# A change to a kernel

A Trainium2 kernel in raw Bass for eight cores. Each change is traced through the code before it is run; then its result is given, and at the end why.

## The inputs

From the reference program:

~~~python
kernel_name = 'mk_recurrent_d1_jaxref_1024_2a0748'
def setup_inputs(seed: int = 0):
    np.random.seed(seed)
    _w = jnp.asarray
    def _L0_attn_setup():
        import math
        import jax, jax.numpy as jnp
        import numpy as np
        NUM_HEADS = 8
        ATTN_STD = np.array([1.0, 2.0, 4.0, 8.0, 1.0, 2.0, 4.0, 8.0], dtype=np.float32)
        ATTN_OFFSET = np.array([-1.0, -2.0, -4.0, -8.0, -1.0, -2.0, -4.0, -8.0], dtype=np.float32)
        def _gaussian_attn_weights(qlen, dtype):
            stds = jnp.asarray(ATTN_STD, dtype=dtype)[:, None, None]
            offs = jnp.asarray(ATTN_OFFSET, dtype=dtype)[:, None, None]
            q = jnp.arange(qlen, dtype=dtype)[None, :, None]
            k = jnp.arange(qlen, dtype=dtype)[None, None, :]
            dist = k - q - offs
            inv_norm = 1.0 / (stds * math.sqrt(2.0 * math.pi))
            return inv_norm * jnp.exp(-0.5 * (dist / stds) ** 2)
        key = jax.random.key(seed)
        k1, k2, k3 = jax.random.split(key, 3)
        B, L, D = (2, 2048, 1024)
        values = jax.random.normal(k1, (B, L, D), dtype=jnp.float32)
        input_weights = 0.02 * jax.random.normal(k2, (D, D), dtype=jnp.float32)
        output_weight = 0.02 * jax.random.normal(k3, (D, D), dtype=jnp.float32)
        return {'values': values, 'input_weights': input_weights, 'output_weight': output_weight}
    _L0_attn_in = _L0_attn_setup()
    def _L0_ffn_setup():
        import jax, jax.numpy as jnp
        import numpy as np
        NUM_EXPERTS = 8
        HIDDEN = 1024
        FFN = 4096
        BATCH = 2
        SEQ = 2048
        key = jax.random.key(seed)
        k_x, k_g, k_u, k_d = jax.random.split(key, 4)
        scale_in = 1.0 / np.sqrt(HIDDEN)
        scale_mid = 1.0 / np.sqrt(FFN)
        return {'hidden_states': jax.random.normal(k_x, (BATCH, SEQ, HIDDEN), dtype=jnp.float32), 'Wg': jax.random.normal(k_g, (NUM_EXPERTS, HIDDEN, FFN), dtype=jnp.float32) * scale_in, 'Wu': jax.random.normal(k_u, (NUM_EXPERTS, HIDDEN, FFN), dtype=jnp.float32) * scale_in, 'Wd': jax.random.normal(k_d, (NUM_EXPERTS, FFN, HIDDEN), dtype=jnp.float32) * scale_mid}
    _L0_ffn_in = _L0_ffn_setup()
    _d = {
        "L0_attn_values": _L0_attn_in["values"],
        "L0_attn_input_weights": _L0_attn_in["input_weights"],
        "L0_attn_output_weight": _L0_attn_in["output_weight"],
        "L0_ffn_Wg": _L0_ffn_in["Wg"],
        "L0_ffn_Wu": _L0_ffn_in["Wu"],
        "L0_ffn_Wd": _L0_ffn_in["Wd"],
    }
    _x0 = _d["L0_attn_values"]
    _d["L0_attn_values"] = jax.random.normal(jax.random.fold_in(jax.random.key(seed), 1), (2, 8192, 1024), dtype=_x0.dtype)
    del _x0
    return _d
~~~

## The kernel

This version passes the check below.

~~~python
import numpy as np
from contextlib import ExitStack
import concourse.bass as bass
import concourse.mybir as mybir
from concourse.bass_utils import run_bass_kernel_spmd
F32 = mybir.dt.float32
F16 = mybir.dt.float16
BF16 = mybir.dt.bfloat16
I32 = mybir.dt.int32
AF = mybir.ActivationFunctionType
ALU = mybir.AluOpType
D = 1024
JC = 8
F = 4096
E = 8
R = 2048
HALO = 128
NT = (R + 2 * HALO) // 128
NM = R // 128
QB = 4
NH = 8
NS = 4
LO = [14, 28, 54, 108]
HI = [144, 160, 190, 252]
PW = [LO[s] + HI[s] for s in range(NS)]
PO = [sum(PW[:s]) for s in range(NS)]
A11, A12, A22, S1, S2, S3, S4 = range(7)
B11, B21, B22, T3, T1, T2, T4 = range(7)
PRODUCTS = [("a", A11, B11, True), ("c", S3, T3, True), ("a", S2, T2, False), ("b", A12, B21, True),
            ("a", S1, T1, False), ("c", A22, T4, False), ("a", S4, B22, False)]
GPC = 4
NP = 2
NG = E * F // 256
NQ = NG // GPC
LAST = NP * NG + 2 * NP * NQ - 1
NGU = 4
NHS = GPC + 1
UNITS = []
for _c in range(NP * NQ):
    UNITS.append(("U", _c // NQ, _c % NQ, 0))
    if _c:
        UNITS += [("D", (_c - 1) // NQ, (_c - 1) % NQ, _j) for _j in range(2)]
    UNITS += [("U", _c // NQ, _c % NQ, _g) for _g in range(1, GPC)]
UNITS += [("D", NP - 1, NQ - 1, _j) for _j in range(2)]
AT = {_u: _k for _k, _u in enumerate(UNITS)}
N_U, N_AF, N_PL = [0], [0], [0]
for _u in UNITS:
    N_U.append(N_U[-1] + (_u[0] == "U"))
    N_AF.append(N_AF[-1] + (1 if _u[0] == "U" else 2))
    N_PL.append(N_PL[-1] + (3 if _u[0] == "U" else 6))
FINALS = []
_k = AT["D", 0, NQ - 1, 1]
for _f, (_after, _who) in enumerate([(_k, "V"), (_k, "V"), (_k + 1, "V"), (_k + 1, "G"),
                                     (_k + 2, "G"), (_k + 3, "G"), (_k + 4, "V"), (_k + 4, "G")]):
    FINALS.append((0, 2 * (_f // 4) + _f % 2 + 4 * (_f % 4 // 2), AT["D", 0, NQ - 1, _f // 4], _after, _who))
_k = AT["D", NP - 1, NQ - 1, 1]
for _f, _who in enumerate(["VG", "VG", "VG", "VG", "VG", "VP", "VP", "VP"]):
    FINALS.append((1, 2 * (_f // 4) + _f % 2 + 4 * (_f % 4 // 2), AT["D", 1, NQ - 1, _f // 4], _k, _who))
F1 = 8
STORED = [0, 1, 2, 3, 4, 5, 6, 7, 8, 9, 10, 13, 11, 14, 12, 15]
N_FV = [2 * sum("V" in t[4] for t in FINALS[:_f + 1]) for _f in range(16)]
N_FG = [2 * sum("G" in t[4] for t in FINALS[:_f + 1]) for _f in range(16)]
V_ORDER = [("T", 0), ("T", 1), ("V", 0, 0, 0), ("T", 2), ("V", 1, 0, 0), ("T", 3), ("V", 2, 0, 0), ("V", 3, 0, 0)]
V_ORDER += [("V", _i, 0, 1) for _i in range(4)] + [("T", 4)] + [("V", _i, 1, None) for _i in range(4)]
V_ORDER += [("T", 5)]
for _i in range(4, NT):
    V_ORDER.append(("V", _i, 0, None))
    if _i + 2 < NT:
        V_ORDER.append(("T", _i + 2))
    V_ORDER.append(("V", _i, 1, None))
class Mem:
    pass
def group(unit):
    return unit[1] * NG + unit[2] * GPC + unit[3]
def chunk(unit):
    return unit[1] * NQ + unit[2]
def finals_after(k, who):
    return [f for f, t in enumerate(FINALS) if t[3] == k and who in t[4]]
def att_cols(qb, h, kt):
    s = h % NS
    k0 = 128 * kt - 512 * qb
    a, b = max(0, k0 - LO[s]), min(512, k0 + HI[s])
    return a, b, PO[s] + a - (k0 - LO[s])
def pool_program(nc, m):
    g = nc.gpsimd
    g.memset(m.ident[:, :], 0.0).then_inc(m.s_const, 1)
    g.wait_ge(m.s_const, 1)
    g.affine_select(out=m.ident[:, :], in_=m.ident[:, :], compare_op=ALU.not_equal, fill=1.0, base=0,
                    pattern=[[-1, 128]], channel_multiplier=1).then_inc(m.s_const, 1)
    g.memset(m.eps_c[:, :], 1e-5).then_inc(m.s_const, 1)
    for iq in range(4):
        g.dma_start(m.wiT[:, iq, :, :], m.wi_h[iq]).then_inc(m.s_wi[iq], 16)
    g.iota(m.io_i[:, :], pattern=[[-1, PW[3]]], base=LO[3], channel_multiplier=1).then_inc(m.s_io, 1)
    g.wait_ge(m.s_io, 1)
    g.tensor_copy(m.io_f[:, :], m.io_i[:, :]).then_inc(m.s_io, 1)
    g.wait_ge(m.s_xn, 10)
    g.dma_start(m.woT[:, :, :], m.wo_h[:, :, :]).then_inc(m.s_wo, 16)
    def load_gu(n):
        g.dma_start(m.gu_raw(n), m.wgu_h[n % NG]).then_inc(m.s_gu[n % NGU], 16)
    def load_wd(n):
        for r in (T3, B11, B22, B21):
            g.dma_start(m.wd(r), m.wd_h[n % NQ, r]).then_inc(m.s_wd[r], 16)
    g.wait_ge(m.s_xn, NT)
    g.wait_ge(m.s_tp, NT)
    load_gu(0)
    load_gu(1)
    g.wait_ge(m.s_v, 2 * NT)
    load_wd(0)
    g.wait_ge(m.s_s, NM)
    load_gu(2)
    load_gu(3)
    def final_sums(f):
        ps, t, _, _, who = FINALS[f]
        g.wait_ge(m.s_fl[m.place(f)], 32 * m.uses(f))
        for dh in range(2):
            cols = slice(512 * dh, 512 * (dh + 1))
            y = m.g_sb[:, t, cols]
            if who == "G":
                g.wait_ge(m.s_fs, 2 * f + dh + 1)
                g.tensor_tensor(y, y, m.sf(f)[:, cols], op=ALU.mult).then_inc(m.s_fx[1], 1)
                g.wait_ge(m.s_fx[1], 2 * sum(u[4] == "G" for u in FINALS[:f]) + dh + 1)
            else:
                g.wait_ge(m.s_fv, N_FV[f] - 1 + dh)
            g.tensor_tensor(y, y, m.xf(f)[:, cols], op=ALU.add).then_inc(m.s_fg, 1)
    for k, unit in enumerate(UNITS):
        if k == LAST:
            final_sums(F1)
        if unit[0] == "U":
            n = group(unit)
            if n == 2:
                for b in range(4):
                    g.wait_ge(m.s_sst[b], 16 * (NM // 4))
            for i, (blk, tg, tu) in enumerate(((A11, 0, 1), (A22, 2, 3), (S3, 4, 5))):
                g.wait_ge(m.s_sl, 4 * N_U[k] + i + 1)
                g.wait_ge(m.s_c, 6 * k + 2 * i + 2)
                g.tensor_tensor(m.H(blk, n), m.tmp[:, tg, :], m.tmp[:, tu, :], op=ALU.mult).then_inc(m.s_pl, 1)
            if n + NGU < NP * NG:
                g.wait_ge(m.s_pr, 14 * (k + 1))
                load_gu(n + NGU)
        else:
            first = unit[2] == 0
            if first and unit[1]:
                for b in range(2):
                    g.wait_ge(m.s_out[b], 16 * (2 * unit[3] + 2))
            for i, (th, dh) in enumerate(((0, 0), (1, 1), (1, 0))):
                for x in range(2):
                    y = m.g_sb[:, 4 * th + 2 * unit[3] + x, 512 * dh:512 * (dh + 1)]
                    g.wait_ge(m.s_c, 6 * k + 2 * i + x + 1)
                    if first:
                        g.tensor_copy(y, m.tmp[:, 2 * i + x, :]).then_inc(m.s_pl, 1)
                    else:
                        g.tensor_tensor(y, y, m.tmp[:, 2 * i + x, :], op=ALU.add).then_inc(m.s_pl, 1)
            if unit[3] == 1 and chunk(unit) + 1 < NP * NQ:
                g.wait_ge(m.s_pr, 14 * (k + 1))
                load_wd(chunk(unit) + 1)
        for f in finals_after(k, "G"):
            if f != F1:
                final_sums(f)
def sync_program(nc, m):
    s = nc.sync
    for i in range(NT):
        if i >= 4:
            s.wait_ge(m.s_xn, i - 3)
        s.dma_start(m.x_t[:, i % 4, :], m.x_h[128 * i:128 * (i + 1), :]).then_inc(m.s_x[i % 4], 16)
    for t in range(NM):
        s.wait_ge(m.s_se, t + 1)
        s.dma_start(m.s_h[128 * t:128 * (t + 1), :], m.s_st(t)).then_inc(m.s_sst[t % 4], 16)
    def load(f):
        r0 = 1024 * FINALS[f][0] + 128 * FINALS[f][1]
        s.dma_start(m.sf(f), m.s_h[r0:r0 + 128, :]).then_inc(m.s_fl[m.place(f)], 16)
        s.dma_start(m.xf(f), m.x_h[HALO + r0:HALO + r0 + 128, :]).then_inc(m.s_fl[m.place(f)], 16)
    def store(f):
        ps, t, _, _, who = FINALS[f]
        r0 = 1024 * ps + 128 * t
        if "G" in who:
            s.wait_ge(m.s_fg, N_FG[f])
        else:
            s.wait_ge(m.s_fv, N_FV[f])
        s.dma_start(m.out_h[r0:r0 + 128, :], m.g_sb[:, t, :]).then_inc(m.s_out[f % 2], 16)
    for b in range(4):
        s.wait_ge(m.s_sst[b], 16 * (NM // 4))
    s.wait_ge(m.s_pr, 14 * (AT["U", 0, NQ - 1, GPC - 1] + 1))
    load(0)
    load(1)
    for f in range(F1):
        store(f)
        load(f + 2)
    for f in range(F1 + 2, 16):
        s.wait_ge(m.s_pr, 14 * (AT["U", NP - 1, NQ - 1, min(f - F1 - 2, GPC - 1)] + 1))
        load(f)
    for f in STORED[F1:]:
        store(f)
    for b in range(2):
        s.wait_ge(m.s_out[b], 16 * 8)
def act_program(nc, m):
    a = nc.scalar
    def tables():
        a.wait_ge(m.s_io, 2)
        for s in range(NS):
            std = float(2 ** s)
            inv_norm = 1.0 / (std * np.sqrt(2.0 * np.pi))
            o = LO[3] - LO[s]
            if s:
                a.wait_ge(m.s_pt, 3 * s)
            a.activation(m.ptmp[:, 0:PW[s]], m.io_f[:, o:o + PW[s]], AF.Square,
                         bias=1.0, scale=1.0 / std).then_inc(m.s_pt, 1)
            a.wait_ge(m.s_pt, 3 * s + 1)
            a.activation(m.ptmp[:, 0:PW[s]], m.ptmp[:, 0:PW[s]], AF.Exp, scale=-0.5).then_inc(m.s_pt, 1)
            a.wait_ge(m.s_pt, 3 * s + 2)
            a.mul(m.ptab[:, PO[s]:PO[s] + PW[s]], m.ptmp[:, 0:PW[s]], inv_norm).then_inc(m.s_pt, 1)
    def sqrt(i):
        if i == 0:
            a.wait_ge(m.s_const, 3)
        a.wait_ge(m.s_ag, i + 1)
        a.activation(m.st(i)[:, 2:3], m.st(i)[:, 1:2], AF.Sqrt,
                     bias=m.eps_c[:, 0:1], scale=1.0).then_inc(m.s_sq, 1)
    n_sq, v = 0, 0
    for item in V_ORDER:
        if item == ("T", 8):
            tables()
        if item[0] == "T":
            i = item[1]
            while n_sq < min(NT, i + 3):
                sqrt(n_sq)
                n_sq += 1
            a.wait_ge(m.s_tp, i + 1)
            a.activation(m.xT_tile(i), m.bank_16(6 + i % 2).rearrange("p (a f) -> p a f", a=JC),
                         AF.Copy).then_inc(m.s_xT, 1)
        elif item[3] != 0:
            _, i, ih, _ = item
            a.wait_ge(m.s_v, v + 1)
            a.activation(m.vtok(i)[:, 512 * ih:512 * (ih + 1)], m.bank(v % 4), AF.Copy).then_inc(m.s_vt, 1)
            v += 1
    for b in range(0, NH * QB, 2):
        h, qb = b % NH, b // NH
        a.wait_ge(m.s_at, b + 1)
        a.activation(m.attT[:, h, 512 * qb:512 * (qb + 1)], m.bank(b % 4), AF.Copy).then_inc(m.s_ae[0], 1)
    for t in range(NM):
        a.wait_ge(m.s_s, t + 1)
        if t >= 4:
            a.wait_ge(m.s_sst[t % 4], 16 * (t // 4))
        a.activation(m.s_st(t), m.bank(4 + 2 * (t % 2), 1024), AF.Copy).then_inc(m.s_se, 1)
    def final_silu(f, dh):
        ps, t, k, _, who = FINALS[f]
        x, i = t % 2, [[0, None], [2, 1]][t // 4][dh]
        if i is None:
            a.wait_ge(m.s_af, N_AF[k] + x + 1)
        else:
            a.wait_ge(m.s_pl, N_PL[k] + 2 * i + x + 1)
        y = m.g_sb[:, t, 512 * dh:512 * (dh + 1)]
        if f < F1:
            a.activation(y, y, AF.Silu).then_inc(m.s_fs, 1)
            return
        q = 2 * (f - F1) + dh
        if 2 <= q < 4:
            a.wait_ge(m.s_c, 6 * LAST + 2)
        elif 4 <= q < 6:
            a.wait_ge(m.s_c, 6 * LAST + 6)
        elif q >= 6:
            a.wait_ge(m.s_fv, N_FV[F1 - 1] + q - 5)
        a.activation(m.fb(q), y, AF.Silu).then_inc(m.s_fs, 1)
    for k, unit in enumerate(UNITS):
        for i, bank in enumerate((m.a, m.c, m.a)):
            for x in range(2):
                if k:
                    step = i + 1 if UNITS[k - 1][0] == "U" else 2 * i + x + 1
                    a.wait_ge(m.s_pl, N_PL[k - 1] + step)
                    if 2 * i + x == 2 and UNITS[k - 1][0] == "U":
                        a.wait_ge(m.s_af, N_AF[k])
                a.wait_ge(m.s_pr, 14 * k + 2 * i + x + 1)
                a.activation(m.tmp[:, 2 * i + x, :], bank(k, x), AF.Copy).then_inc(m.s_sn, 1)
            if k == LAST and i == 1:
                a.wait_ge(m.s_af, N_AF[k])
                final_silu(F1, 0)
                final_silu(F1, 1)
        if unit[0] == "U":
            for i in range(3):
                a.wait_ge(m.s_c, 6 * k + 2 * i + 1)
                a.activation(m.tmp[:, 2 * i, :], m.tmp[:, 2 * i, :], AF.Silu).then_inc(m.s_sl, 1)
            a.wait_ge(m.s_pr, 14 * k + 13)
            a.wait_ge(m.s_pl, N_PL[k] + 2)
            a.activation(m.tmp[:, 2, :], m.a(k, 0), AF.Silu).then_inc(m.s_sl, 1)
        for f, t in enumerate(FINALS):
            if t[3] == k and f != F1:
                final_silu(f, 0)
                final_silu(f, 1)
def dve_program(nc, m):
    v = nc.vector
    def stats(i):
        v.wait_ge(m.s_x[i % 4], 16 * (i // 4 + 1))
        v.bn_stats(m.st(i)[:, 4:10], m.x_t[:, i % 4, 0:512]).then_inc(m.s_bn, 1)
        v.bn_stats(m.st(i)[:, 10:16], m.x_t[:, i % 4, 512:1024]).then_inc(m.s_bn, 1)
        v.wait_ge(m.s_bn, 2 * i + 2)
        v.bn_aggr(m.st(i)[:, 0:2], m.st(i)[:, 4:16]).then_inc(m.s_ag, 1)
    stats(0)
    for i in range(NT):
        if i + 1 < NT:
            stats(i + 1)
        v.wait_ge(m.s_sq, i + 1)
        v.reciprocal(m.st(i)[:, 3:4], m.st(i)[:, 2:3]).then_inc(m.s_rc, 1)
        v.wait_ge(m.s_rc, i + 1)
        if i >= 2:
            v.wait_ge(m.s_tp, i - 1)
        v.tensor_scalar(m.xn_b[:, i % 2, :], m.x_t[:, i % 4, :], m.st(i)[:, 0:1], m.st(i)[:, 3:4],
                        op0=ALU.subtract, op1=ALU.mult).then_inc(m.s_xn, 1)
    for b in range(1, NH * QB, 2):
        h, qb = b % NH, b // NH
        v.wait_ge(m.s_at, b + 1)
        v.tensor_copy(m.attT[:, h, 512 * qb:512 * (qb + 1)], m.bank(b % 4)).then_inc(m.s_ae[1], 1)
    def x_sum(r, ps):
        a21 = m.xT[:, ps, 0:4, 512:1024]
        if r == S1:
            v.tensor_tensor(m.X(S1, ps), a21, m.X(A22, ps), op=ALU.add).then_inc(m.s_xs, 1)
        elif r == S3:
            v.wait_ge(m.s_xs, 4 * ps + 1)
            v.tensor_tensor(m.X(S3, ps), m.X(A11, ps), a21, op=ALU.subtract).then_inc(m.s_xs, 1)
        elif r == S2:
            v.wait_ge(m.s_xs, 4 * ps + 1)
            v.tensor_tensor(m.X(S2, ps), m.X(S1, ps), m.X(A11, ps), op=ALU.subtract).then_inc(m.s_xs, 1)
        else:
            v.wait_ge(m.s_xs, 4 * ps + 3)
            v.tensor_tensor(m.X(S4, ps), m.X(A12, ps), m.X(S2, ps), op=ALU.subtract).then_inc(m.s_xs, 1)
    def gu_sums(n):
        w = lambda r: m.gu_sb[:, n % NGU, 1024 * r:1024 * (r + 1)]
        v.wait_ge(m.s_gu[n % NGU], 16 * (n // NGU + 1))
        v.tensor_tensor(w(T1), w(T3), w(B11), op=ALU.subtract).then_inc(m.s_cg, 1)
        v.wait_ge(m.s_cg, 4 * n + 1)
        v.tensor_tensor(w(T3), w(B22), w(T3), op=ALU.subtract).then_inc(m.s_cg, 1)
        v.tensor_tensor(w(T2), w(B22), w(T1), op=ALU.subtract).then_inc(m.s_cg, 1)
        v.wait_ge(m.s_cg, 4 * n + 3)
        v.tensor_tensor(w(T4), w(B21), w(T2), op=ALU.subtract).then_inc(m.s_cg, 1)
    def wd_sums(n, half):
        if half == 0:
            for r in (T3, B11, B22, B21):
                v.wait_ge(m.s_wd[r], 16 * (n + 1))
            v.tensor_tensor(m.wd(T1), m.wd(T3), m.wd(B11), op=ALU.subtract).then_inc(m.s_cw, 1)
            v.wait_ge(m.s_cw, 4 * n + 1)
            v.tensor_tensor(m.wd(T3), m.wd(B22), m.wd(T3), op=ALU.subtract).then_inc(m.s_cw, 1)
        else:
            v.tensor_tensor(m.wd(T2), m.wd(B22), m.wd(T1), op=ALU.subtract).then_inc(m.s_cw, 1)
            v.wait_ge(m.s_cw, 4 * n + 3)
            v.tensor_tensor(m.wd(T4), m.wd(B21), m.wd(T2), op=ALU.subtract).then_inc(m.s_cw, 1)
    v.wait_ge(m.s_at, NH * QB)
    for r in (S1, S3, S2, S4):
        x_sum(r, 0)
    gu_sums(0)
    gu_sums(1)
    def final_sums(f):
        ps, t, _, _, who = FINALS[f]
        v.wait_ge(m.s_fl[m.place(f)], 32 * m.uses(f))
        col = [slice(0, 512), slice(512, 1024)]
        y = [m.g_sb[:, t, c] for c in col]
        g = y if f < F1 else [m.fb(2 * (f - F1) + dh) for dh in range(2)]
        n = 2 * sum(u[4] in ("V", "VP") for u in FINALS[:f])
        for dh in range(2):
            v.wait_ge(m.s_fs, 2 * f + dh + 1)
            if who == "VG":
                v.tensor_tensor(y[dh], g[dh], m.sf(f)[:, col[dh]], op=ALU.mult).then_inc(m.s_fv, 1)
            else:
                v.tensor_tensor(g[dh], g[dh], m.sf(f)[:, col[dh]], op=ALU.mult).then_inc(m.s_fx[0], 1)
        if who != "VG":
            for dh in range(2):
                v.wait_ge(m.s_fx[0], n + dh + 1)
                v.tensor_tensor(y[dh], g[dh], m.xf(f)[:, col[dh]], op=ALU.add).then_inc(m.s_fv, 1)
    for k, unit in enumerate(UNITS):
        if k == LAST:
            final_sums(F1)
        turn = unit == ("U", 0, NQ - 1, GPC - 1)
        for i, bank in enumerate((m.b, m.a, m.c)):
            for x in range(2):
                t = m.tmp[:, 2 * i + x, :]
                v.wait_ge(m.s_sn, 6 * k + 2 * i + x + 1)
                v.wait_ge(m.s_pr, 14 * k + 7 + 2 * i + x)
                v.tensor_tensor(t, t, bank(k, x), op=ALU.add).then_inc(m.s_c, 1)
            if turn:
                v.wait_ge(m.s_pr, 14 * k + 10)
                x_sum((S1, S3, S2)[i], 1)
        if turn:
            v.wait_ge(m.s_pr, 14 * (k + 1))
            x_sum(S4, 1)
        if unit[0] == "U":
            n = group(unit)
            if n == 2:
                for b in range(4):
                    v.wait_ge(m.s_sst[b], 16 * (NM // 4))
            nu = N_U[k]
            if k > LAST - 3 and unit[3] >= 2:
                wd_sums(chunk(unit), unit[3] - 2)
            v.wait_ge(m.s_sl, 4 * nu + 4)
            v.wait_ge(m.s_pr, 14 * k + 14)
            v.tensor_tensor(m.H(A12, n), m.tmp[:, 2, :], m.a(k, 1), op=ALU.mult).then_inc(m.s_af, 1)
            v.wait_ge(m.s_pl, N_PL[k] + 3)
            v.tensor_tensor(m.H(S1, n), m.H(S3, n), m.H(A22, n), op=ALU.add).then_inc(m.s_hc, 1)
            v.wait_ge(m.s_hc, 4 * nu + 1)
            v.tensor_tensor(m.H(S3, n), m.H(A11, n), m.H(S3, n), op=ALU.subtract).then_inc(m.s_hc, 1)
            v.tensor_tensor(m.H(S2, n), m.H(S1, n), m.H(A11, n), op=ALU.subtract).then_inc(m.s_hc, 1)
            v.wait_ge(m.s_hc, 4 * nu + 3)
            v.wait_ge(m.s_af, N_AF[k + 1])
            v.tensor_tensor(m.H(S4, n), m.H(A12, n), m.H(S2, n), op=ALU.subtract).then_inc(m.s_hc, 1)
            if n + 2 < NP * NG:
                gu_sums(n + 2)
            if unit[3] >= 2 and k <= LAST - 3:
                wd_sums(chunk(unit), unit[3] - 2)
        else:
            if unit[2] == 0 and unit[1]:
                for b in range(2):
                    v.wait_ge(m.s_out[b], 16 * (2 * unit[3] + 2))
            for x in range(2):
                y = m.g_sb[:, 2 * unit[3] + x, 512:1024]
                v.wait_ge(m.s_pr, 14 * k + 13 + x)
                if unit[2] == 0:
                    v.tensor_copy(y, m.a(k, x)).then_inc(m.s_af, 1)
                else:
                    v.tensor_tensor(y, y, m.a(k, x), op=ALU.add).then_inc(m.s_af, 1)
        for f in finals_after(k, "V"):
            if f != F1:
                final_sums(f)
def pe_program(nc, m):
    p = nc.tensor
    nv = 0
    for item in V_ORDER:
        if item[0] == "T":
            i = item[1]
            if i == 0:
                p.wait_ge(m.s_const, 2)
            p.wait_ge(m.s_xn, i + 1)
            if i >= 2:
                p.wait_ge(m.s_xT, i - 1)
            tb = m.bank_16(6 + i % 2)
            for jc in range(JC):
                inst = p.transpose(tb[:, 128 * jc:128 * (jc + 1)],
                                   m.xn_b[:, i % 2, 128 * jc:128 * (jc + 1)], m.ident[:, :])
            inst.then_inc(m.s_tp, 1)
        else:
            _, i, ih, part = item
            p.wait_ge(m.s_xT, i + 1)
            for iq in (2 * ih, 2 * ih + 1):
                if part in (None, iq - 2 * ih):
                    p.wait_ge(m.s_wi[iq], 16)
            b = i % 4 if part is not None else nv % 4
            if nv >= 4 and part is None:
                p.wait_ge(m.s_vt, nv - 3)
            out = m.bank(b).rearrange("p (q f) -> p q f", q=2)
            for jc in range(JC):
                if part is None:
                    inst = p.matmul(out, m.xT_tile(i)[:, jc, :], m.wiT[:, 2 * ih:2 * ih + 2, jc, :],
                                    start=(jc == 0), stop=(jc == JC - 1))
                else:
                    inst = p.matmul(out[:, part, :], m.xT_tile(i)[:, jc, :], m.wiT[:, 2 * ih + part, jc, :],
                                    start=(jc == 0), stop=(jc == JC - 1), skip_group_check=True)
            if part != 0:
                inst.then_inc(m.s_v, 1)
                nv += 1
    p.wait_ge(m.s_vt, 2 * NT)
    p.wait_ge(m.s_pt, 3 * NS)
    for b in range(NH * QB):
        h, qb = b % NH, b // NH
        if b >= 4:
            p.wait_ge(m.s_ae[b % 2], (b - 4) // 2 + 1)
        kts = range(4 * qb - 1, 4 * qb + 5)
        for kt in kts:
            c0, c1, o = att_cols(qb, h, kt)
            inst = p.matmul(m.bank(b % 4)[:, c0:c1], m.vtok(kt + 1)[:, 128 * h:128 * (h + 1)],
                            m.ptab[:, o:o + c1 - c0], start=(kt == kts[0]), stop=(kt == kts[-1]),
                            skip_group_check=True)
        inst.then_inc(m.s_at, 1)
    p.wait_ge(m.s_wo, 16)
    for t in range(NM):
        if t % 4 == 0:
            p.wait_ge(m.s_ae[0], 4 * (t // 4 + 1))
            p.wait_ge(m.s_ae[1], 4 * (t // 4 + 1))
        if t >= 2:
            p.wait_ge(m.s_se, t - 1)
        for ih in range(2):
            for jc in range(JC):
                inst = p.matmul(m.bank(4 + 2 * (t % 2) + ih), m.attT[:, jc, 128 * t:128 * (t + 1)],
                                m.woT[:, jc, 512 * ih:512 * (ih + 1)],
                                start=(jc == 0), stop=(jc == JC - 1))
        inst.then_inc(m.s_s, 1)
    p.wait_ge(m.s_se, NM)
    for k, unit in enumerate(UNITS):
        if unit[0] == "U":
            p.wait_ge(m.s_cg, 4 * (group(unit) + 1))
        else:
            p.wait_ge(m.s_cw, 4 * (chunk(unit) + 1))
            u = AT["U", unit[1], unit[2], GPC - 1]
        for i, (where, ra, rb, start) in enumerate(PRODUCTS):
            for x in range(2):
                if unit[0] == "U" and ra >= S1:
                    p.wait_ge(m.s_xs, 4 * unit[1] + {S1: 1, S3: 2, S2: 3, S4: 4}[ra])
                elif unit[0] == "D" and ra >= S1:
                    p.wait_ge(m.s_hc, 4 * N_U[u] + {S1: 1, S3: 2, S2: 3, S4: 4}[ra])
                elif unit[0] == "D" and ra == A12:
                    p.wait_ge(m.s_af, N_AF[u + 1])
                elif unit[0] == "D":
                    p.wait_ge(m.s_pl, N_PL[u] + {A11: 1, A22: 2}[ra])
                if i == 0 and k >= 2:
                    if UNITS[k - 2][0] == "D":
                        p.wait_ge(m.s_af, N_AF[k - 2] + x + 1)
                    elif x == 0:
                        p.wait_ge(m.s_sl, 4 * N_U[k - 2] + 4)
                    else:
                        p.wait_ge(m.s_af, N_AF[k - 1])
                elif i == 1 and k:
                    p.wait_ge(m.s_c, 6 * (k - 1) + 5 + x)
                elif i == 2:
                    p.wait_ge(m.s_sn, 6 * k + 1 + x)
                elif i == 3 and k:
                    p.wait_ge(m.s_c, 6 * (k - 1) + 1 + x)
                elif i == 4:
                    p.wait_ge(m.s_sn, 6 * k + 5 + x)
                elif i == 5:
                    p.wait_ge(m.s_sn, 6 * k + 3 + x)
                elif i == 6:
                    p.wait_ge(m.s_c, 6 * k + 3 + x)
                out = (m.a if where == "a" else m.b if where == "b" else m.c)(k, x)
                for kt in range(4):
                    if unit[0] == "U":
                        n = group(unit)
                        lhs = m.gu(n, rb, x, kt)
                        rhs = m.X(ra, unit[1])[:, kt, :]
                    else:
                        j = 2 * unit[3] + x
                        lhs = m.H(ra, GPC * chunk(unit) + kt)[:, 128 * j:128 * (j + 1)]
                        rhs = m.wd(rb)[:, 512 * kt:512 * (kt + 1)]
                    inst = p.matmul(out, lhs, rhs, start=(start and kt == 0), stop=(kt == 3),
                                    skip_group_check=True)
                inst.then_inc(m.s_pr, 1)
def build_program():
    nc = bass.Bass("TRN2", target_bir_lowering=False)
    m = Mem()
    m.x_h = nc.dram_tensor("x", [NT * 128, D], F32, kind="ExternalInput")
    m.wi_h = nc.dram_tensor("wiT", [4, 128, JC, 256], F32, kind="ExternalInput")
    m.wo_h = nc.dram_tensor("woT", [128, JC, D], F32, kind="ExternalInput")
    m.wgu_h = nc.dram_tensor("wgu", [NG, 128, 4 * 1024], F32, kind="ExternalInput")
    m.wd_h = nc.dram_tensor("wd", [NQ, 4, 128, 2048], F32, kind="ExternalInput")
    m.out_h = nc.dram_tensor("out", [R, D], F32, kind="ExternalOutput")
    m.s_h = nc.dram_tensor("s_spill", [R, D], F32, kind="Internal")
    with ExitStack() as es:
        def sbuf(name, shape, dt):
            return es.enter_context(nc.sbuf_tensor(name, shape, dt))
        def sem(name):
            return es.enter_context(nc.semaphore(name))
        m.xT = sbuf("xnT", [128, NP, JC, 1024], F16)
        xs = sbuf("x_sums", [128, 3, 4, 512], F16)
        x_at = {S1: 0, S2: 1, S4: 2}
        def x_op(r, ps):
            if r in x_at:
                return xs[:, x_at[r], :, :]
            k0 = 4 if r in (A12, A22) else 0
            c0 = 0 if r in (A11, A12) else 512
            return m.xT[:, ps, k0:k0 + 4, c0:c0 + 512]
        m.X = x_op
        m.g_sb = sbuf("g_sb", [128, 8, D], F32)
        h_sb = sbuf("h_sb", [128, NHS, 7, 512], BF16)
        m.H = lambda r, n: h_sb[:, n % NHS, r, :]
        wd_sb = sbuf("wd_sb", [128, 7, 2048], BF16)
        m.wd = lambda r: wd_sb[:, r, :]
        m.gu_sb = sbuf("gu_sb", [128, NGU, 7 * 1024], BF16)
        m.gu_raw = lambda n: m.gu_sb[:, n % NGU, 0:4096]
        m.gu = lambda n, r, x, kt: m.gu_sb[:, n % NGU, 1024 * r + 512 * x + 128 * kt:
                                           1024 * r + 512 * x + 128 * kt + 128]
        m.tmp = sbuf("tmp", [128, 6, 512], F32)
        stat = sbuf("stat", [128, 4, 16], F32)
        m.st = lambda i: stat[:, i % 4, :]
        m.ident = sbuf("ident", [128, 128], F16)
        m.eps_c = sbuf("eps_c", [128, 1], F32)
        m.attT = m.g_sb[:, :, :].rearrange("p a b -> p (a b)").bitcast(BF16).rearrange("p (a f) -> p a f", a=JC)
        h_flat = h_sb[:, :, :, :].rearrange("p a b c -> p (a b c)")
        wd_flat = wd_sb[:, :, :].rearrange("p a b -> p (a b)")
        m.wiT = wd_flat[:, 0:8192].rearrange("p (q a f) -> p q a f", q=4, a=JC)
        m.vtok = lambda i: h_flat[:, D * i:D * (i + 1)] if i < 15 else wd_flat[:, 8192 + D * (i - 15):8192 + D * (i - 14)]
        s_st = h_flat[:, 7168:15360].bitcast(F32)
        m.s_st = lambda t: s_st[:, D * (t % 4):D * (t % 4) + D]
        gu_flat = m.gu_sb[:, :, :].rearrange("p a b -> p (a b)")
        m.x_t = gu_flat[:, 0:8192].bitcast(F32).rearrange("p (a f) -> p a f", a=4)
        m.xn_b = gu_flat[:, 8192:10240].bitcast(F16).rearrange("p (a f) -> p a f", a=2)
        m.woT = gu_flat[:, 14336:22528].rearrange("p (a f) -> p a f", a=JC)
        xs_flat = xs[:, :, :, :].rearrange("p a b c -> p (a b c)")
        xTh = xs_flat[:, 0:2048].rearrange("p (a b c) -> p a b c", a=2, b=JC)
        m.ptab = xs_flat[:, 2048:2048 + sum(PW)].bitcast(BF16)
        pt_w = xs_flat[:, 3072:3072 + 6 * PW[3]].bitcast(F32)
        m.io_f, m.ptmp = pt_w[:, 0:PW[3]], pt_w[:, PW[3]:2 * PW[3]]
        m.io_i = pt_w[:, 2 * PW[3]:3 * PW[3]].bitcast(I32)
        m.xT_tile = lambda i: (m.xT[:, (i - 1) // 8, :, 128 * ((i - 1) % 8):128 * ((i - 1) % 8) + 128]
                               if 0 < i < NT - 1 else xTh[:, 0 if i == 0 else 1, :, :])
        fin = m.xT[:, :, :, :].rearrange("p s a b -> p (s a b)").bitcast(F32)
        def final_place(f):
            if f < F1 + 2:
                return f % 2
            return {10: 4, 11: 5, 12: 6, 13: 7, 14: 2, 15: 3}[f]
        def final_at(f, xs01):
            pl = final_place(f)
            if pl < 4:
                return fin[:, 2048 * pl + D * xs01:2048 * pl + D * xs01 + D]
            slot = (NP * NG + pl - 4 - GPC) % NGU
            return m.gu_sb[:, slot, 2048 * xs01:2048 * xs01 + 2048].bitcast(F32)
        m.place = final_place
        m.uses = lambda f: f // 2 + 1 if f < F1 + 2 else 1
        m.sf = lambda f: final_at(f, 0)
        m.xf = lambda f: final_at(f, 1)
        psum = es.enter_context(nc.psum_tensor("psum", [128, 4096], F32))
        psum_16 = psum[:, :].bitcast(F16)
        m.bank = lambda i, w=512: psum[:, 512 * i:512 * i + w]
        m.bank_16 = lambda i: psum_16[:, 1024 * i:1024 * (i + 1)]
        m.a = lambda k, x: m.bank(2 * (k % 2) + x)
        m.b = lambda k, x: m.bank(4 + x)
        m.c = lambda k, x: m.bank(6 + x)
        m.fb = lambda q: m.bank([2 * ((LAST + 1) % 2), 2 * ((LAST + 1) % 2) + 1, 4, 5, 6, 7][q % 6])
        m.s_const, m.s_io, m.s_pt = sem("s_const"), sem("s_io"), sem("s_pt")
        m.s_x = [sem(f"s_x{i}") for i in range(4)]
        m.s_bn, m.s_ag, m.s_sq, m.s_rc = sem("s_bn"), sem("s_ag"), sem("s_sq"), sem("s_rc")
        m.s_xn, m.s_tp, m.s_xT = sem("s_xn"), sem("s_tp"), sem("s_xT")
        m.s_wi, m.s_wo = [sem(f"s_wi{i}") for i in range(4)], sem("s_wo")
        m.s_v, m.s_vt = sem("s_v"), sem("s_vt")
        m.s_at, m.s_ae = sem("s_at"), [sem("s_ae0"), sem("s_ae1")]
        m.s_s, m.s_se = sem("s_s"), sem("s_se")
        m.s_sst = [sem(f"s_sst{i}") for i in range(4)]
        m.s_gu = [sem(f"s_gu{i}") for i in range(NGU)]
        m.s_wd = [sem(f"s_wd{i}") for i in range(4)]
        m.s_xs, m.s_cg, m.s_cw = sem("s_xs"), sem("s_cg"), sem("s_cw")
        m.s_pr = sem("s_pr")
        m.s_sn, m.s_c = sem("s_sn"), sem("s_c")
        m.s_sl, m.s_pl = sem("s_sl"), sem("s_pl")
        m.s_af, m.s_hc = sem("s_af"), sem("s_hc")
        m.s_fs, m.s_fx = sem("s_fs"), [sem("s_fx0"), sem("s_fx1")]
        m.s_fv, m.s_fg = sem("s_fv"), sem("s_fg")
        m.s_fl = [sem(f"s_fl{i}") for i in range(8)]
        m.s_out = [sem("s_out0"), sem("s_out1")]
        pool_program(nc, m)
        sync_program(nc, m)
        act_program(nc, m)
        dve_program(nc, m)
        pe_program(nc, m)
    nc.finalize()
    return nc
def kernel(L0_attn_values, L0_attn_input_weights, L0_attn_output_weight,
           L0_ffn_Wg, L0_ffn_Wu, L0_ffn_Wd):
    x = np.asarray(L0_attn_values, dtype=np.float32)
    wi = np.asarray(L0_attn_input_weights, dtype=np.float32)
    wo = np.asarray(L0_attn_output_weight, dtype=np.float32)
    wg = np.asarray(L0_ffn_Wg, dtype=np.float32)
    wu = np.asarray(L0_ffn_Wu, dtype=np.float32)
    wd = np.asarray(L0_ffn_Wd, dtype=np.float32)
    B, L, _ = x.shape
    wiT = np.ascontiguousarray(wi.T.reshape(JC, 128, 4, 256).transpose(2, 1, 0, 3))
    woT = np.ascontiguousarray(wo.T.reshape(JC, 128, D).transpose(1, 0, 2))
    wgu = np.empty((E, 16, 128, 4, 2, 4, 128), dtype=np.float32)
    for x01, w in enumerate((wg, wu)):
        w7 = w.reshape(E, 2, 4, 128, 16, 2, 128)
        for r, (rh, ch) in enumerate(((0, 0), (1, 0), (1, 1), (0, 1))):
            wgu[:, :, :, r, x01] = w7[:, rh, :, :, :, ch, :].transpose(0, 3, 2, 1, 4)
    wdp = np.empty((E, 4, 4, 128, 4, 512), dtype=np.float32)
    w7 = wd.reshape(E, 4, 4, 2, 128, 2, 512)
    for r, (rh, ch) in enumerate(((0, 0), (1, 0), (1, 1), (0, 1))):
        wdp[:, :, r] = w7[:, :, :, rh, :, ch, :].transpose(0, 1, 3, 2, 4)
    nc = build_program()
    in_maps = []
    for c in range(8):
        b, s0 = c // 4, (c % 4) * R
        xp = np.zeros((NT * 128, D), dtype=np.float32)
        lo, hi = max(0, s0 - HALO), min(L, s0 + R + HALO)
        xp[lo - (s0 - HALO):hi - (s0 - HALO)] = x[b, lo:hi]
        in_maps.append({"x": xp, "wiT": wiT, "woT": woT, "wgu": wgu.reshape(NG, 128, 4096),
                        "wd": wdp.reshape(NQ, 4, 128, 2048)})
    res = run_bass_kernel_spmd(nc, in_maps, core_ids=list(range(8)))
    out = np.empty((B, L, D), dtype=np.float32)
    for c in range(8):
        b, s0 = c // 4, (c % 4) * R
        out[b, s0:s0 + R] = res.results[c]["out"]
    return out
~~~

## The check

Each version is built for the chip and then run in the instruction-level simulator with its race detector on. The run must end, and the outputs must be finite and agree with the reference within bounds. A version can fail by a data race, a semaphore race, a deadlock, NaN or inf, wrong values, a read of memory that it has not written, or a refusal by the build. The simulator fills memory that was never written with NaN and refuses most reads of bytes that still belong to an earlier tile. The race detector takes semaphore waits and drains, with what follows from them, as order. Queue order serves between TensorE's matmuls and transposes, except in the row-tile case below; on another engine it does not order a compute instruction's write after an earlier compute instruction's read, whatever the distance. It also counts as data races, when nothing orders them, two engines on one PSUM bank and 32-partition quadrant, reads included; two matmuls from different row tiles of one tiling mode into one bank and quadrant; and two Pool instructions in which different Q7 cores both read or both write the same 16 partitions, the cores being counted from each operand's start partition. A wait on an engine's compute instruction covers its earlier compute instructions. Most reads of SBUF or PSUM bytes last written under another tensor's name are refused, padding included.

## Change 1, to the kernel above

~~~diff
--- before.py
+++ after.py
@@ -50,14 +50,14 @@
     N_PL.append(N_PL[-1] + (3 if _u[0] == "U" else 6))
 FINALS = []
 _k = AT["D", 0, NQ - 1, 1]
-for _f, (_after, _who) in enumerate([(_k, "V"), (_k, "V"), (_k + 1, "V"), (_k + 1, "G"),
-                                     (_k + 2, "G"), (_k + 3, "G"), (_k + 4, "V"), (_k + 4, "G")]):
-    FINALS.append((0, 2 * (_f // 4) + _f % 2 + 4 * (_f % 4 // 2), AT["D", 0, NQ - 1, _f // 4], _after, _who))
+for _f, (_after, _who, _send) in enumerate([(_k, "V", _k + 1), (_k, "V", _k + 1), (_k + 1, "V", _k + 2),
+                                            (_k + 1, "G", _k + 1), (_k + 2, "G", _k + 2), (_k + 3, "G", _k + 3),
+                                            (_k + 4, "G", _k + 4), (_k + 4, "V", _k + 4)]):
+    FINALS.append((0, 2 * (_f // 4) + _f % 2 + 4 * (_f % 4 // 2), AT["D", 0, NQ - 1, _f // 4], _after, _who, _send))
 _k = AT["D", NP - 1, NQ - 1, 1]
-for _f, _who in enumerate(["VG", "VG", "VG", "VG", "VG", "VP", "VP", "VP"]):
-    FINALS.append((1, 2 * (_f // 4) + _f % 2 + 4 * (_f % 4 // 2), AT["D", 1, NQ - 1, _f // 4], _k, _who))
+for _f in range(8):
+    FINALS.append((1, 2 * (_f // 4) + _f % 2 + 4 * (_f % 4 // 2), AT["D", 1, NQ - 1, _f // 4], _k, "V", _k))
 F1 = 8
-STORED = [0, 1, 2, 3, 4, 5, 6, 7, 8, 9, 10, 13, 11, 14, 12, 15]
 N_FV = [2 * sum("V" in t[4] for t in FINALS[:_f + 1]) for _f in range(16)]
 N_FG = [2 * sum("G" in t[4] for t in FINALS[:_f + 1]) for _f in range(16)]
 V_ORDER = [("T", 0), ("T", 1), ("V", 0, 0, 0), ("T", 2), ("V", 1, 0, 0), ("T", 3), ("V", 2, 0, 0), ("V", 3, 0, 0)]
@@ -75,7 +75,7 @@
 def chunk(unit):
     return unit[1] * NQ + unit[2]
 def finals_after(k, who):
-    return [f for f, t in enumerate(FINALS) if t[3] == k and who in t[4]]
+    return [f for f, t in enumerate(FINALS) if t[3] == k and t[4] == who]
 def att_cols(qb, h, kt):
     s = h % NS
     k0 = 128 * kt - 512 * qb
@@ -109,22 +109,27 @@
     g.wait_ge(m.s_s, NM)
     load_gu(2)
     load_gu(3)
-    def final_sums(f):
-        ps, t, _, _, who = FINALS[f]
-        g.wait_ge(m.s_fl[m.place(f)], 32 * m.uses(f))
+    def final_products(f):
+        ps, t, _, _, who, _ = FINALS[f]
+        g.wait_ge(m.s_fl[m.place(f)], 16 * m.uses(f))
         for dh in range(2):
             cols = slice(512 * dh, 512 * (dh + 1))
             y = m.g_sb[:, t, cols]
-            if who == "G":
-                g.wait_ge(m.s_fs, 2 * f + dh + 1)
-                g.tensor_tensor(y, y, m.sf(f)[:, cols], op=ALU.mult).then_inc(m.s_fx[1], 1)
-                g.wait_ge(m.s_fx[1], 2 * sum(u[4] == "G" for u in FINALS[:f]) + dh + 1)
-            else:
-                g.wait_ge(m.s_fv, N_FV[f] - 1 + dh)
-            g.tensor_tensor(y, y, m.xf(f)[:, cols], op=ALU.add).then_inc(m.s_fg, 1)
+            g.wait_ge(m.s_fs, 2 * f + dh + 1)
+            g.tensor_tensor(y, y, m.sf(f)[:, cols], op=ALU.mult).then_inc(m.s_fg, 1)
+    def send(f):
+        ps, t, _, _, who, _ = FINALS[f]
+        r0 = 1024 * ps + 128 * t
+        if f == 0:
+            g.wait_ge(m.s_pre, 16)
+        if who == "G":
+            g.wait_ge(m.s_fg, N_FG[f])
+        else:
+            g.wait_ge(m.s_fv, N_FV[f])
+        g.dma_start(m.out_h[r0:r0 + 128, :], m.g_sb[:, t, :], accum_op=ALU.add).then_inc(m.s_out[f % 4], 16)
     for k, unit in enumerate(UNITS):
         if k == LAST:
-            final_sums(F1)
+            send(F1)
         if unit[0] == "U":
             n = group(unit)
             if n == 2:
@@ -140,8 +145,8 @@
         else:
             first = unit[2] == 0
             if first and unit[1]:
-                for b in range(2):
-                    g.wait_ge(m.s_out[b], 16 * (2 * unit[3] + 2))
+                for b in range(4):
+                    g.wait_ge(m.s_out[b], 16 * (unit[3] + 1))
             for i, (th, dh) in enumerate(((0, 0), (1, 1), (1, 0))):
                 for x in range(2):
                     y = m.g_sb[:, 4 * th + 2 * unit[3] + x, 512 * dh:512 * (dh + 1)]
@@ -153,9 +158,11 @@
             if unit[3] == 1 and chunk(unit) + 1 < NP * NQ:
                 g.wait_ge(m.s_pr, 14 * (k + 1))
                 load_wd(chunk(unit) + 1)
-        for f in finals_after(k, "G"):
-            if f != F1:
-                final_sums(f)
+        for f, t in enumerate(FINALS):
+            if t[3] == k and t[4] == "G":
+                final_products(f)
+            if t[5] == k and f != F1:
+                send(f)
 def sync_program(nc, m):
     s = nc.sync
     for i in range(NT):
@@ -165,33 +172,21 @@
     for t in range(NM):
         s.wait_ge(m.s_se, t + 1)
         s.dma_start(m.s_h[128 * t:128 * (t + 1), :], m.s_st(t)).then_inc(m.s_sst[t % 4], 16)
-    def load(f):
-        r0 = 1024 * FINALS[f][0] + 128 * FINALS[f][1]
-        s.dma_start(m.sf(f), m.s_h[r0:r0 + 128, :]).then_inc(m.s_fl[m.place(f)], 16)
-        s.dma_start(m.xf(f), m.x_h[HALO + r0:HALO + r0 + 128, :]).then_inc(m.s_fl[m.place(f)], 16)
-    def store(f):
-        ps, t, _, _, who = FINALS[f]
-        r0 = 1024 * ps + 128 * t
-        if "G" in who:
-            s.wait_ge(m.s_fg, N_FG[f])
-        else:
-            s.wait_ge(m.s_fv, N_FV[f])
-        s.dma_start(m.out_h[r0:r0 + 128, :], m.g_sb[:, t, :]).then_inc(m.s_out[f % 2], 16)
     for b in range(4):
         s.wait_ge(m.s_sst[b], 16 * (NM // 4))
-    s.wait_ge(m.s_pr, 14 * (AT["U", 0, NQ - 1, GPC - 1] + 1))
-    load(0)
-    load(1)
-    for f in range(F1):
-        store(f)
-        load(f + 2)
-    for f in range(F1 + 2, 16):
-        s.wait_ge(m.s_pr, 14 * (AT["U", NP - 1, NQ - 1, min(f - F1 - 2, GPC - 1)] + 1))
-        load(f)
-    for f in STORED[F1:]:
-        store(f)
-    for b in range(2):
-        s.wait_ge(m.s_out[b], 16 * 8)
+    s.wait_ge(m.s_pr, 14 * 8)
+    s.dma_start(m.out_h[:, :], m.x_h[HALO:HALO + R, :]).then_inc(m.s_pre, 16)
+    for f in range(16):
+        r0 = 1024 * FINALS[f][0] + 128 * FINALS[f][1]
+        if f == 0:
+            s.wait_ge(m.s_pr, 14 * (AT["U", 0, NQ - 1, GPC - 1] + 1))
+        elif 4 <= f < 12:
+            s.wait_ge(m.s_out[f % 4], 16 * (f // 4))
+        elif f == 12:
+            s.wait_ge(m.s_pr, 14 * (AT["U", NP - 1, NQ - 1, GPC - 1] + 1))
+        s.dma_start(m.sf(f), m.s_h[r0:r0 + 128, :]).then_inc(m.s_fl[m.place(f)], 16)
+    for b in range(4):
+        s.wait_ge(m.s_out[b], 16 * 4)
 def act_program(nc, m):
     a = nc.scalar
     def tables():
@@ -241,7 +236,7 @@
             a.wait_ge(m.s_sst[t % 4], 16 * (t // 4))
         a.activation(m.s_st(t), m.bank(4 + 2 * (t % 2), 1024), AF.Copy).then_inc(m.s_se, 1)
     def final_silu(f, dh):
-        ps, t, k, _, who = FINALS[f]
+        ps, t, k, _, who, _ = FINALS[f]
         x, i = t % 2, [[0, None], [2, 1]][t // 4][dh]
         if i is None:
             a.wait_ge(m.s_af, N_AF[k] + x + 1)
@@ -345,26 +340,18 @@
         x_sum(r, 0)
     gu_sums(0)
     gu_sums(1)
-    def final_sums(f):
-        ps, t, _, _, who = FINALS[f]
-        v.wait_ge(m.s_fl[m.place(f)], 32 * m.uses(f))
-        col = [slice(0, 512), slice(512, 1024)]
-        y = [m.g_sb[:, t, c] for c in col]
-        g = y if f < F1 else [m.fb(2 * (f - F1) + dh) for dh in range(2)]
-        n = 2 * sum(u[4] in ("V", "VP") for u in FINALS[:f])
+    def final_products(f):
+        ps, t, _, _, who, _ = FINALS[f]
+        v.wait_ge(m.s_fl[m.place(f)], 16 * m.uses(f))
         for dh in range(2):
+            cols = slice(512 * dh, 512 * (dh + 1))
+            y = m.g_sb[:, t, cols]
+            g = y if f < F1 else m.fb(2 * (f - F1) + dh)
             v.wait_ge(m.s_fs, 2 * f + dh + 1)
-            if who == "VG":
-                v.tensor_tensor(y[dh], g[dh], m.sf(f)[:, col[dh]], op=ALU.mult).then_inc(m.s_fv, 1)
-            else:
-                v.tensor_tensor(g[dh], g[dh], m.sf(f)[:, col[dh]], op=ALU.mult).then_inc(m.s_fx[0], 1)
-        if who != "VG":
-            for dh in range(2):
-                v.wait_ge(m.s_fx[0], n + dh + 1)
-                v.tensor_tensor(y[dh], g[dh], m.xf(f)[:, col[dh]], op=ALU.add).then_inc(m.s_fv, 1)
+            v.tensor_tensor(y, g, m.sf(f)[:, cols], op=ALU.mult).then_inc(m.s_fv, 1)
     for k, unit in enumerate(UNITS):
         if k == LAST:
-            final_sums(F1)
+            final_products(F1)
         turn = unit == ("U", 0, NQ - 1, GPC - 1)
         for i, bank in enumerate((m.b, m.a, m.c)):
             for x in range(2):
@@ -403,8 +390,8 @@
                 wd_sums(chunk(unit), unit[3] - 2)
         else:
             if unit[2] == 0 and unit[1]:
-                for b in range(2):
-                    v.wait_ge(m.s_out[b], 16 * (2 * unit[3] + 2))
+                for b in range(4):
+                    v.wait_ge(m.s_out[b], 16 * (unit[3] + 1))
             for x in range(2):
                 y = m.g_sb[:, 2 * unit[3] + x, 512:1024]
                 v.wait_ge(m.s_pr, 14 * k + 13 + x)
@@ -414,7 +401,7 @@
                     v.tensor_tensor(y, y, m.a(k, x), op=ALU.add).then_inc(m.s_af, 1)
         for f in finals_after(k, "V"):
             if f != F1:
-                final_sums(f)
+                final_products(f)
 def pe_program(nc, m):
     p = nc.tensor
     nv = 0
@@ -585,20 +572,9 @@
         m.xT_tile = lambda i: (m.xT[:, (i - 1) // 8, :, 128 * ((i - 1) % 8):128 * ((i - 1) % 8) + 128]
                                if 0 < i < NT - 1 else xTh[:, 0 if i == 0 else 1, :, :])
         fin = m.xT[:, :, :, :].rearrange("p s a b -> p (s a b)").bitcast(F32)
-        def final_place(f):
-            if f < F1 + 2:
-                return f % 2
-            return {10: 4, 11: 5, 12: 6, 13: 7, 14: 2, 15: 3}[f]
-        def final_at(f, xs01):
-            pl = final_place(f)
-            if pl < 4:
-                return fin[:, 2048 * pl + D * xs01:2048 * pl + D * xs01 + D]
-            slot = (NP * NG + pl - 4 - GPC) % NGU
-            return m.gu_sb[:, slot, 2048 * xs01:2048 * xs01 + 2048].bitcast(F32)
-        m.place = final_place
-        m.uses = lambda f: f // 2 + 1 if f < F1 + 2 else 1
-        m.sf = lambda f: final_at(f, 0)
-        m.xf = lambda f: final_at(f, 1)
+        m.place = lambda f: f % 4 if f < 12 else f - 8
+        m.uses = lambda f: f // 4 + 1 if f < 12 else 1
+        m.sf = lambda f: fin[:, D * m.place(f):D * m.place(f) + D]
         psum = es.enter_context(nc.psum_tensor("psum", [128, 4096], F32))
         psum_16 = psum[:, :].bitcast(F16)
         m.bank = lambda i, w=512: psum[:, 512 * i:512 * i + w]
@@ -623,10 +599,9 @@
         m.s_sn, m.s_c = sem("s_sn"), sem("s_c")
         m.s_sl, m.s_pl = sem("s_sl"), sem("s_pl")
         m.s_af, m.s_hc = sem("s_af"), sem("s_hc")
-        m.s_fs, m.s_fx = sem("s_fs"), [sem("s_fx0"), sem("s_fx1")]
-        m.s_fv, m.s_fg = sem("s_fv"), sem("s_fg")
+        m.s_fs, m.s_fv, m.s_fg, m.s_pre = sem("s_fs"), sem("s_fv"), sem("s_fg"), sem("s_pre")
         m.s_fl = [sem(f"s_fl{i}") for i in range(8)]
-        m.s_out = [sem("s_out0"), sem("s_out1")]
+        m.s_out = [sem(f"s_out{i}") for i in range(4)]
         pool_program(nc, m)
         sync_program(nc, m)
         act_program(nc, m)
~~~

### Trace

1. Hunks in order.
- FINALS tuples gain a sixth field, the unit after which Pool sends. For `_k = AT["D",0,NQ-1,1]`: f0, f1, f2 and f7 are "V", f3 to f6 are "G". All of pass 1 is "V". `STORED` goes.
- `finals_after` compares `t[4] == who`.
- Pool: `final_sums` becomes `final_products` (multiply only, `s_fg`) plus `send`, an accumulating DMA into `out_h` that increments `s_out[f % 4]`.
- Pool and DVE wait on four `s_out` semaphores at the first D units of pass 1.
- Sync: a prefill `out_h <- x_h` (`s_pre`), one load per final (s only), and no stores.
- DVE: `final_products`, one multiply from `g` into `y`, incrementing `s_fv`.
- Layout: 1024-column places in `fin`; the gu slots are no longer borrowed. `s_fx` is removed, `s_pre` and two `s_out` are added.

2. Leftover names. `m.xf`, `m.s_fx`, `STORED`, the inner `store` and the `final_sums` callers are all gone from the printed code. The tuple is unpacked as `ps, t, k, _, who, _` in ACT and `ps, t, _, _, who, _` elsewhere, six fields each. The ACT loop uses `t[3]` only. No stale index remains.

3. Space of `fin`. xT holds 2*8*1024 = 16384 F16 per partition, or 8192 F32. Places 0..7 at 1024 each fill it exactly. Places 0..3 are F32 0..4095, which is xT of pass 0; places 4..7 are pass 1.

4. Can load(0) overwrite xT while it is read? It waits `14 * (AT["U", 0, NQ - 1, GPC - 1] + 1)` on `s_pr`, all pass-0 U products. DVE's `x_sum(r, 0)` reads came before `s_xs`, on which those matmuls waited. Loads 1..3 follow on the same sequencer after that wait. Loads 12..15 use places 4..7 and wait for the last U unit of pass 1, after the pass-1 x_sums by the same chain.

5. Place reuse. Load 4 (place 0) waits `s_out[0] >= 16`, so send(0) has landed; Pool sent it after `s_fv >= N_FV[0] = 2`, so DVE's reads of sf(0) are over. Load 8 waits `s_out[0] >= 32`, meaning send(4), issued after `s_fg >= N_FG[4] = 4`. Load 11 waits `s_out[3] >= 32`, meaning send(7), issued after `s_fv >= 8`. Each old reader is covered.

6. Load counts. `s_fl[place]` gets 16 per load now, and waits are `16 * uses`: f0 16, f4 32, f8 48, f12 16. The second load on a semaphore is issued only after the send of the first, which follows the wait on it, so no two loads share a semaphore in flight.

7. Do s_fv and s_fg match? N_FV: f0 2, f1 4, f2 6, f7 8, f8 10, up to f15 24. DVE issues 0, 1 after `_k`, 2 after `_k+1`, 7 after `_k+4`, 8 at LAST, then 9..15. That is the counted order. N_FG: f3 2, f4 4, f5 6, f6 8; Pool issues them in that order. ACT issues silu 0,1 / 2,3 / 4 / 5 / 6,7 / 8 / 9..15, so `s_fs >= 2f+dh+1` names the right one.

8. PSUM buffers `fb(q)`. q=6 reuses the bank of q=0 and waits `N_FV[F1 - 1] + q - 5` = 9, the first DVE product of f8. q=15 waits 18, which is product q=9, on the same bank as 15 % 6 = 3. Each DVE product now increments `s_fv` straight after its only read of the bank, so the wait fits. A DVE read and an ACT write never share a bank meanwhile. The DVE operand mix, one PSUM input and one SBUF input, is allowed: the Trainium skill's PSUM page limits VectorE to one PSUM tensor input. Pool's multiply touches `g_sb` and `fin` only, both SBUF.

9. The added DMA `accum_op=ALU.add`. It is issued from gpsimd, F32 to F32; the Trainium skill's DMA page ties accumulate to SWDGE. That page also warns that an accumulate beside another access of the same bytes loses writes. What else touches those rows? The prefill covers all 2048 rows; send(0) is the first send in Pool's order (at `_k+1` f=0 is enumerated first) and waits `s_pre >= 16`, so every later send follows. Each f has its own 128 rows: t over f 0..7 is 0,1,4,5,2,3,6,7, and `ps` gives the upper half. No overlap. The destination was written by the prefill, so no unwritten byte is read. The keyword's spelling is the builder's business and is not settled by printed text.

10. Values. The prefill sets out[r] = x[HALO + r]; the send adds silu(y)*s. That matches the old `xf` rows at HALO + r0.

11. Same-engine order before a send. For "G", `g.wait_ge(m.s_fg, N_FG[f])` stands between the Pool product and the DMA. For "V", the `s_fv` wait does. Pool products wait `s_fs`, so ACT's in-place silu is complete.

12. Reuse of g_sb in pass 1. D(1,0,0) writes tiles 0,1,4,5, which are f0..f3: `s_out[0..3] >= 16`. D(1,0,1) writes 2,3,6,7, which are f4..f7: `>= 32`. Both Pool and DVE have these waits before their writes. These replace the counts 32 and 64 on two semaphores.

13. Could `s_out[0] >= 16` be met by a different send? Send(4) needs sf(4), loaded after sync saw send(0) complete; the same holds for 5, 6, 7 behind 1, 2, 3. Send(8) follows load 8, which follows `>= 32`; 9..11 likewise. DVE's own waits precede its products for 8. Sends 12..15 may overlap 8..11 on a semaphore, but the only later wait is the final 64, which needs all four. No ambiguity.

14. Deadlock by hand. At `_k+1` Pool sends 0 and 1, then needs silu(3) from ACT at the end of that unit, whose U work Pool has already done. At `_k+2` send(2) comes before products(4), and load 4 hangs on send(0), already issued. At `_k+3` load 5 hangs on send(1). At `_k+4` load 6 hangs on send(2), load 7 on send(3); products(6), send(6), then send(7) waits DVE's products(7) at that unit's end, which need only ACT and load 7. D(1,0,0) is `_k+5`, so its waits have their sends issued. At LAST, DVE does products(8) first; ACT's silu of f8 comes after copies i=0 and 1, needing `s_pr` and unit LAST-1 only. Load 8 needs send(4). Pool's send(8) waits DVE, which does not wait for Pool's LAST work there. Sync's loads 9..15 need sends 5..7 or `s_pr`. No cycle appears.

15. End. Sync waits each `s_out[b] >= 64`: four sends each. The prefill is covered through Pool's `s_pre` wait.

16. Weighing. No fault was found. The riskiest new access is the accumulating send over prefilled DRAM rows, closed by `g.wait_ge(m.s_pre, 16)`; next is the reuse of places, closed by `s.wait_ge(m.s_out[f % 4], 16 * (f // 4))`. The remaining doubt is how the builder and simulator take the accumulating DMA. The forecast is a pass.

Verdict before the run: it passes the check (chance of passing: 87 in 100).

### Result

The version passed the check. It also gave the right result on a Trainium2 chip.

## Why change 1 passed

A near version deadlocked:

~~~text
DeadlockException: Deadlock detected!
simulate(): machine quiescent with 5 timeline(s) still parked — deadlock:
  Core 0: SP waits for PL, PL waits for SP.
  Core 0: SP is stuck at I-4863 (EventSemaphore, just before kernel.py:187): s_out0 (Sem160) is 0 and must be >= 16. PL I-2439 (DMACopy, kernel.py:129) would add 16, but comes 7 instructions after I-2432, where PL is stuck; 7 more instructions would add to it.
  Core 0: PL is stuck at I-2432 (EventSemaphore, just before kernel.py:119): s_fl1 (Sem153) is 16 and must be >= 32. SP I-4866 (DMACopy, kernel.py:187) would add 16, but comes 3 instructions after I-4863, where SP is stuck; 3 more instructions would add to it.
[cut]
~~~

From that version to this one (the hunks that bear on the fault; 3 others are left out):

~~~diff
--- before.py
+++ after.py
@@ -127,5 +127,5 @@
         else:
             g.wait_ge(m.s_fv, N_FV[f])
-        g.dma_start(m.out_h[r0:r0 + 128, :], m.g_sb[:, t, :], accum_op=ALU.add).then_inc(m.s_out[f % 2], 16)
+        g.dma_start(m.out_h[r0:r0 + 128, :], m.g_sb[:, t, :], accum_op=ALU.add).then_inc(m.s_out[f % 4], 16)
     for k, unit in enumerate(UNITS):
         if k == LAST:
@@ -159,7 +159,7 @@
                 g.wait_ge(m.s_pr, 14 * (k + 1))
                 load_wd(chunk(unit) + 1)
-        for f in finals_after(k, "G"):
-            final_products(f)
         for f, t in enumerate(FINALS):
+            if t[3] == k and t[4] == "G":
+                final_products(f)
             if t[5] == k and f != F1:
                 send(f)
@@ -181,11 +181,11 @@
         if f == 0:
             s.wait_ge(m.s_pr, 14 * (AT["U", 0, NQ - 1, GPC - 1] + 1))
-        elif 2 <= f < F1 + 2:
-            s.wait_ge(m.s_out[f % 2], 16 * (f // 2))
-        elif f >= F1 + 2:
-            s.wait_ge(m.s_pr, 14 * (AT["U", NP - 1, NQ - 1, min(f - F1 - 2, GPC - 1)] + 1))
+        elif 4 <= f < 12:
+            s.wait_ge(m.s_out[f % 4], 16 * (f // 4))
+        elif f == 12:
+            s.wait_ge(m.s_pr, 14 * (AT["U", NP - 1, NQ - 1, GPC - 1] + 1))
         s.dma_start(m.sf(f), m.s_h[r0:r0 + 128, :]).then_inc(m.s_fl[m.place(f)], 16)
-    for b in range(2):
-        s.wait_ge(m.s_out[b], 16 * 8)
+    for b in range(4):
+        s.wait_ge(m.s_out[b], 16 * 4)
 def act_program(nc, m):
     a = nc.scalar
@@ -573,17 +573,7 @@
                                if 0 < i < NT - 1 else xTh[:, 0 if i == 0 else 1, :, :])
         fin = m.xT[:, :, :, :].rearrange("p s a b -> p (s a b)").bitcast(F32)
-        def final_place(f):
-            if f < F1 + 2:
-                return f % 2
-            return {10: 4, 11: 5, 12: 6, 13: 7, 14: 2, 15: 3}[f]
-        def final_at(f, xs01):
-            pl = final_place(f)
-            if pl < 4:
-                return fin[:, 2048 * pl + D * xs01:2048 * pl + D * xs01 + D]
-            slot = (NP * NG + pl - 4 - GPC) % NGU
-            return m.gu_sb[:, slot, 2048 * xs01:2048 * xs01 + 2048].bitcast(F32)
-        m.place = final_place
-        m.uses = lambda f: f // 2 + 1 if f < F1 + 2 else 1
-        m.sf = lambda f: final_at(f, 0)
+        m.place = lambda f: f % 4 if f < 12 else f - 8
+        m.uses = lambda f: f // 4 + 1 if f < 12 else 1
+        m.sf = lambda f: fin[:, D * m.place(f):D * m.place(f) + D]
         psum = es.enter_context(nc.psum_tensor("psum", [128, 4096], F32))
         psum_16 = psum[:, :].bitcast(F16)
~~~

The place most open to breaking is the ring between Pool and Sync. Pool's `final_products` needs a loaded place, Sync's load into a reused place needs a landed send, and Pool issues that send itself. What decides is the code: an engine parked on a wait issues nothing behind it.

The near version shows the ring closed. There Pool ran every "G" product of a unit before any send. At `_k + 1` that is `final_products(3)`, with place 3 % 2 = 1 and use 2, so it waits for 32: the message has `s_fl1` at 16, needing 32. Load 3 lies on SP three instructions past I-4863, where load 2 waits for `s_out0` to reach 16. The first instruction to add that is send(0), seven instructions behind Pool's stuck wait; the seven others that would add to it are later Pool sends.

Here two edits each remove this cycle. With `m.place = lambda f: f % 4 if f < 12 else f - 8`, only `elif 4 <= f < 12:` waits on sends, so load 3 needs none. And the single loop over f puts send(0) and send(1) ahead of `final_products(3)`. Later reuse also closes: load 4 needs send(0), load 5 send(1), load 6 send(2), load 7 send(3), all issued before the products that use them. Either edit alone: not run.

The trace in hindsight. The forecast was right. Step 14 decided it: it puts sends 0 and 1 ahead of the work on f3 at `_k+1` and pairs loads 4 to 7 with sends 0 to 3, which is the ring that the near version closed. Steps 5 and 6 hold on recount, with counts 16, 32 and 48 for f0, f4 and f8. Step 9 left the spelling of `accum_op` open; the build and both runs accept it. Its order rests on `g.wait_ge(m.s_pre, 16)` and disjoint rows, which the code shows.

To carry over. When a change moves result sends onto an engine that also consumes loads gated by those sends, list that engine's order per unit. Check that each send stands before the first consumer whose load, or an earlier load on the same queue, waits for it.
